# First full version of the adaLN-conditioned low-rank layer with a block-routed FFN: five hand-synchronised engine streams, float32r high/low splits and a rotating staging buffer

A Trainium2 kernel in raw Bass, reviewed for correctness before it was run.

## The reference

~~~python
import numpy as np
import jax
import jax.numpy as jnp
def _softmax(x, axis=-1):
    return jax.nn.softmax(x, axis=axis)
def _gelu(x):
    return jax.nn.gelu(x, approximate=True)
def _silu(x):
    return jax.nn.silu(x)
def _sigmoid(x):
    return jax.nn.sigmoid(x)
def _layernorm(x, axis=-1, eps=1e-05):
    m = jnp.mean(x, axis=axis, keepdims=True)
    v = jnp.var(x, axis=axis, keepdims=True)
    return (x - m) / jnp.sqrt(v + eps)
def _scatter_add(tgt, idx, src, axis=0):
    return tgt.at[idx].add(src)
def _segment_sum(src, seg, n):
    return jax.ops.segment_sum(src, seg, n)
kernel_name = 'mk_adaln_ffn_d1_seqx_r2_b56b73'
def setup_inputs(seed: int=0):
    np.random.seed(seed)
    _w = jnp.asarray
    def _rec_inputs():
        import jax
        import jax.numpy as jnp
        _rk = jax.random.key(seed)
        x = -0.0003929 + 0.9999 * jax.random.normal(jax.random.fold_in(_rk, 1), (16, 512, 512), jnp.float32)
        _lenS = 512 - jax.random.randint(jax.random.fold_in(_rk, 7), (16,), 0, max(1, 512 // 4) + 1, jnp.int32)
        _lenS2 = 512 - jax.random.randint(jax.random.fold_in(_rk, 8), (16,), 0, max(1, 512 // 4) + 1, jnp.int32)
        fside_Bx1x1024x16_0 = 0.00222621 + 0.99962 * jax.random.normal(jax.random.fold_in(_rk, 11), (16, 1, 512, 16), jnp.float32)
        cond_1024 = -0.00745576 + 0.997402 * jax.random.normal(jax.random.fold_in(_rk, 12), (16, 512), jnp.float32)
        return (x, fside_Bx1x1024x16_0, cond_1024)
    x, fside_Bx1x1024x16_0, cond_1024 = _rec_inputs()
    def _L0_cond_setup():
        import jax, jax.numpy as jnp
        import numpy as np
        B, F_, IN, OUT, R = (32, 256, 512, 512, 16)
        key = jax.random.key(seed)
        ks = jax.random.split(key, 6)
        x = jax.random.normal(ks[0], (B, F_, IN), dtype=jnp.float32)
        u = jax.random.normal(ks[1], (B, 1, OUT, R), dtype=jnp.float32)
        v = jax.random.normal(ks[2], (B, 1, IN, R), dtype=jnp.float32)
        b = jax.random.normal(ks[3], (B, 1, OUT), dtype=jnp.float32)
        lim = 1.0 / np.sqrt(IN)
        W = jax.random.uniform(ks[4], (OUT, IN), minval=-lim, maxval=lim, dtype=jnp.float32)
        fc_bias = jax.random.uniform(ks[5], (OUT,), minval=-lim, maxval=lim, dtype=jnp.float32)
        return {'x': x, 'u': u, 'v': v, 'b': b, 'W': W, 'fc_bias': fc_bias}
    _L0_cond_all = _L0_cond_setup()
    _L0_cond_in = {k: v for k, v in _L0_cond_all.items() if k in ('W', 'fc_bias')}
    del _L0_cond_all
    def _L0_ffn_setup():
        import jax, jax.numpy as jnp
        import numpy as np
        N_BLOCKS = 16
        BLOCK = 128
        TOP_K = N_BLOCKS // 4
        key = jax.random.key(seed)
        ks = jax.random.split(key, 7)
        D, H = (512, 2048)
        s = lambda k, shape, scale: jax.random.normal(k, shape, dtype=jnp.float32) * scale
        return {'x': s(ks[0], (4, 2048, D), 1.0), 'w_router': s(ks[1], (D, N_BLOCKS), 0.03), 'b_router': s(ks[2], (N_BLOCKS,), 0.01), 'w1': s(ks[3], (H, D), 0.03), 'b1': s(ks[4], (H,), 0.01), 'w2': s(ks[5], (D, H), 0.03), 'b2': s(ks[6], (D,), 0.01)}
    _L0_ffn_all = _L0_ffn_setup()
    _L0_ffn_in = {k: v for k, v in _L0_ffn_all.items() if k in ('w_router', 'b_router', 'w1', 'b1', 'w2', 'b2')}
    del _L0_ffn_all
    return {'x': x, 'fside_Bx1x1024x16_0': fside_Bx1x1024x16_0, 'cond_1024': cond_1024, 'L0_cond_W': _L0_cond_in['W'], 'L0_cond_fc_bias': _L0_cond_in['fc_bias'], 'L0_ffn_w_router': _L0_ffn_in['w_router'], 'L0_ffn_b_router': _L0_ffn_in['b_router'], 'L0_ffn_w1': _L0_ffn_in['w1'], 'L0_ffn_b1': _L0_ffn_in['b1'], 'L0_ffn_w2': _L0_ffn_in['w2'], 'L0_ffn_b2': _L0_ffn_in['b2']}
def reference(x, fside_Bx1x1024x16_0, cond_1024, L0_cond_W, L0_cond_fc_bias, L0_ffn_w_router, L0_ffn_b_router, L0_ffn_w1, L0_ffn_b1, L0_ffn_w2, L0_ffn_b2):
    import jax
    import jax.numpy as jnp
    def _L0_cond_ref(x, u, v, b, W, fc_bias):
        import jax, jax.numpy as jnp
        import numpy as np
        B, F_, IN, OUT, R = (32, 256, 512, 512, 16)
        inch = x.shape[-1]
        r = v.shape[-1]
        z1 = jnp.einsum('bfi,bir->bfr', x, v[:, 0]) / inch
        z = jnp.einsum('bfr,bor->bfo', z1, u[:, 0]) / r
        y = jnp.einsum('bfi,oi->bfo', x, W) + fc_bias + z + b
        return jax.nn.gelu(y, approximate=False)
    def _L0_ffn_ref(x, w_router, b_router, w1, b1, w2, b2):
        import jax, jax.numpy as jnp
        import numpy as np
        N_BLOCKS = 16
        BLOCK = 128
        TOP_K = N_BLOCKS // 4
        orig_shape = x.shape
        D = orig_shape[-1]
        xf = x.reshape(-1, D)
        prob = jax.nn.softmax(xf @ w_router + b_router, axis=-1)
        _, idx = jax.lax.top_k(prob, TOP_K)
        mask = (idx[:, :, None] == jnp.arange(N_BLOCKS)[None, None, :]).any(axis=1)
        mask = mask.astype(x.dtype)
        w1b = w1.reshape(N_BLOCKS, BLOCK, D)
        b1b = b1.reshape(N_BLOCKS, BLOCK)
        w2b = jnp.transpose(w2.reshape(D, N_BLOCKS, BLOCK), (1, 2, 0))
        h = jax.nn.relu(jnp.einsum('nd,ebd->neb', xf, w1b) + b1b[None])
        y = jnp.einsum('neb,ebd,ne->nd', h, w2b, mask)
        y = y + b2[None, :]
        return y.reshape(orig_shape)
    x = x + _L0_ffn_ref(_L0_cond_ref(x, fside_Bx1x1024x16_0, fside_Bx1x1024x16_0, cond_1024[:, None, :], L0_cond_W, L0_cond_fc_bias), L0_ffn_w_router, L0_ffn_b_router, L0_ffn_w1, L0_ffn_b1, L0_ffn_w2, L0_ffn_b2)
    return x
_drawn_inputs = setup_inputs
def setup_inputs(seed=0):
    import zlib
    import numpy as np
    out = dict(_drawn_inputs(seed))
    spreads = {}
    factors = {'L0_ffn_b1': 8.0, 'L0_ffn_b2': 5.677}
    for name, (base, spread) in spreads.items():
        noise = np.random.default_rng([zlib.crc32(name.encode()), seed]).standard_normal(out[name].shape)
        drawn = base * np.exp(spread * noise) if base else spread * noise
        out[name] = jnp.asarray(drawn.astype(out[name].dtype))
    for name, factor in factors.items():
        out[name] = (out[name] * factor).astype(out[name].dtype)
    return out
~~~

## The kernel

A first version; none has passed the check yet.

The kernel computes `x + FFN(GELU(...))` for 16 batches of 512 tokens with features on partitions. The low-rank term is folded into the first weight per batch. Matmul operands are split into float32r high and low parts to recover near-fp32 accuracy, which keeps the top-4 routing faithful. Top-4 block masks become rows of zero or a huge bf16 value, broadcast over partitions and applied with a `min` before the ReLU. One static order drives the tensor engine, and a derived order drives loads, ScalarE and VectorE so that consecutive batches overlap.

~~~python
from contextlib import ExitStack
import concourse.bass as bass
from concourse import mybir
P = 128
NT = 16
D = 512
NE = 16
KC = D // P
NTOK = 512
TOPK = 4
NSTAGE = 4
NBANK = 4
NHB = 3
ALU = mybir.AluOpType
ACT = mybir.ActivationFunctionType
AX = mybir.AxisListType
F32 = mybir.dt.float32
F32R = mybir.dt.float32r
BF16 = mybir.dt.bfloat16
LOWRANK_SCALE = 1.0 / (512 * 16)
KEEP = 3.3895313892515355e38
HI, LO = 0, 1
def tensor_order():
    out = [("we", 0, k) for k in range(KC)] + [("W", 0, c) for c in range(KC)]
    out += [("r", 0), ("lt", 0), ("f1", 0, 0), ("mt", 0), ("f1", 0, 1)]
    for t in range(NT):
        more = t + 1 < NT
        for e in range(12):
            out.append(("f1", t, e + 2))
            if more and 3 <= e + 2 <= 6:
                out.append(("we", t + 1, e - 1))
            out.append(("f2", t, e))
        if more:
            out += [("f1", t, 14), ("f1", t, 15)]
            out += [("W", t + 1, c) for c in range(KC)]
            out += [("f2", t, 12), ("r", t + 1), ("f2", t, 13), ("lt", t + 1), ("f2", t, 14),
                    ("f1", t + 1, 0), ("f2", t, 15), ("mt", t + 1), ("f1", t + 1, 1)]
        else:
            out += [("f1", t, 14), ("f2", t, 12), ("f1", t, 15), ("f2", t, 13), ("f2", t, 14), ("f2", t, 15)]
    return out
def side_order(order):
    out = [("F", 0)]
    for g in order:
        kind, t = g[0], g[1]
        if kind == "f2":
            if g[2] == 15:
                out.append(("y", t))
            continue
        if kind == "f1":
            e = g[2]
            if e == 0:
                continue
            if t == 0 and e + 1 < NE:
                out.append(("ws", e + 1))
            out.append(g)
            if t + 1 < NT:
                if e == 2:
                    out.append(("F", t + 1))
                if 7 <= e <= 10:
                    out.append(("x", t + 1, e - 7))
            if e != 15 or t + 1 == NT:
                out.append(("relu", t, e))
            continue
        if kind == "W" and t == 0 and g[2] == 0:
            out += [("x", 0, k) for k in range(KC)] + [("ws", 0)]
        out.append(g)
        if kind == "W" and g[2] == KC - 1 and t > 0:
            out.append(("relu", t - 1, 15))
        if kind == "r" and t == 0:
            out.append(("ws", 1))
        if kind == "mt":
            out += [("f1", t, 0), ("relu", t, 0)]
    return out
def stage_order(side):
    out = []
    for g in side:
        if g[0] == "F":
            out.append(g)
        elif g[0] == "we":
            out.append(g)
        elif g[0] == "x":
            out.append(g)
        elif g[0] == "ws":
            out += [("ws", g[1], 0), ("ws", g[1], 1)]
        elif g[0] == "y":
            out += [("y", g[1], c) for c in range(KC)]
    return out
def adaln_ffn(nc, xT, fT, condT, wT, fcT, wrT, br, w1T, b1T, w2T, b2T, outT):
    order = tensor_order()
    side = side_order(order)
    stage = stage_order(side)
    slot_of = {g: n for n, g in enumerate(stage)}
    banked = [g for g in order if g[0] != "f2"]
    bank_of = {g: n for n, g in enumerate(banked)}
    with ExitStack() as ctx:
        def sb(name, shape, dt):
            return ctx.enter_context(nc.sbuf_tensor(name, shape, dt))
        def sem(name):
            return ctx.enter_context(nc.semaphore(name))
        w1s = sb("w1s", [P, NE, 2, D], F32R)
        w2s = sb("w2s", [P, NE, 2, D], F32R)
        wls = sb("wls", [P, KC, 2, D], F32R)
        xs = sb("xs", [P, KC, 2, NTOK], F32R)
        gs = sb("gs", [P, KC, 2, NTOK], F32R)
        hs = sb("hs", [P, NHB, 2, NTOK], F32R)
        fa = sb("fa", [P, D], F32R)
        fb = sb("fb", [P, D], F32R)
        wrs = sb("wrs", [P, KC, 2 * NE], F32R)
        stg = sb("stg", [P, NSTAGE, D], F32)
        tv = sb("tv", [P, 2, NTOK], F32)
        tg = sb("tg", [P, 2, NTOK], F32)
        lgT = sb("lgT", [2 * NE, NTOK], F32)
        mrow = sb("mrow", [NE, NTOK], BF16)
        mflat = sb("mflat", [P, 4, NTOK], BF16)
        mbc = sb("mbc", [P, 2, NTOK], BF16)
        idb = sb("idb", [P, P], BF16)
        fold = sb("fold", [2 * NE, NE], F32)
        fcb = sb("fcb", [P, KC], F32)
        cnd = sb("cnd", [P, NT, KC], F32)
        gbias = sb("gbias", [P, NT, KC], F32)
        b1c = sb("b1c", [P, NE], F32)
        b2c = sb("b2c", [P, KC], F32)
        brc = sb("brc", [2 * NE, 1], F32)
        wrf = sb("wrf", [P, KC, NE], F32)
        lmax = sb("lmax", [P, 4], F32)
        lsub = sb("lsub", [P, 4, NE], F32)
        lexp = sb("lexp", [P, 4, NE], F32)
        lsum = sb("lsum", [P, 4], F32)
        lrec = sb("lrec", [P, 4], F32)
        prob = sb("prob", [P, 4, NE + 4], F32)
        top = sb("top", [P, 4, 8], F32)
        rep = sb("rep", [P, 4, NE + 4], F32)
        keep = sb("keep", [P, 4, NE], BF16)
        yb = [ctx.enter_context(nc.psum_tensor(f"yb{c}", [P, NTOK], F32)) for c in range(KC)]
        wb = [ctx.enter_context(nc.psum_tensor(f"wb{c}", [P, NTOK], F32)) for c in range(NBANK)]
        s_ld = [sem(f"s_ld{n}") for n in range(NSTAGE)]
        s_st = [sem(f"s_st{n}") for n in range(NSTAGE)]
        s_cld = sem("s_cld")
        s_z = sem("s_z")
        s_bz = sem("s_bz")
        s_cst = sem("s_cst")
        s_gb = sem("s_gb")
        s_wrh = sem("s_wrh")
        s_wrl = sem("s_wrl")
        p_we, p_W, p_r, p_lt, p_mt = (sem(n) for n in ("p_we", "p_W", "p_r", "p_lt", "p_mt"))
        p_f1, p_f2, p_y = (sem(n) for n in ("p_f1", "p_f2", "p_y"))
        a_fa, a_fb, a_wh, a_xh, a_sh = (sem(n) for n in ("a_fa", "a_fb", "a_wh", "a_xh", "a_sh"))
        a_gel, a_relu, a_exp, a_mrow = (sem(n) for n in ("a_gel", "a_relu", "a_exp", "a_mrow"))
        v_fl, v_wa, v_wl, v_xl, v_sl = (sem(n) for n in ("v_fl", "v_wa", "v_wl", "v_xl", "v_sl"))
        v_gh, v_gl, v_t, v_l, v_lg = (sem(n) for n in ("v_gh", "v_gl", "v_t", "v_l", "v_lg"))
        v_mx, v_sub, v_k, v_keep, v_y = (sem(n) for n in ("v_mx", "v_sub", "v_k", "v_keep", "v_y"))
        g_bc = sem("g_bc")
        d_mask = sem("d_mask")
        def f2_done(t, e):
            if e == 15:
                return p_y, 4 * (t + 1)
            return p_f2, 15 * t + e + 1
        def bank_read(g):
            kind, t = g[0], g[1]
            if kind == "we":
                return v_wa, 4 * t + g[2] + 1
            if kind == "W":
                return a_gel, 4 * t + g[2] + 1
            if kind == "r":
                return v_lg, t + 1
            if kind == "lt":
                return v_sub, t + 1
            if kind == "mt":
                return a_mrow, t + 1
            return v_t, 16 * t + g[2] + 1
        def stage_read(n):
            g = stage[n]
            kind, t = g[0], g[1]
            if kind == "F":
                return v_fl, 3 * (t + 1)
            if kind == "we":
                return v_wl, 4 * t + g[2] + 1
            if kind == "x":
                return v_xl, 4 * t + g[2] + 1
            if kind == "ws":
                return v_sl, 2 * t + g[2] + 1
            return s_st[n % NSTAGE], 16 * len([m for m in range(n % NSTAGE, n + 1, NSTAGE) if stage[m][0] == "y"])
        def bank(g):
            return wb[bank_of[g] % NBANK]
        def piece(g):
            return stg[:, slot_of[g] % NSTAGE, :]
        def piece_in(g):
            n = slot_of[g]
            return s_ld[n % NSTAGE], 16 * (n // NSTAGE + 1)
        def waiter(eng):
            seen = {}
            def wait(pair):
                s, v = pair
                if v > 0 and seen.get(s.name, 0) < v:
                    seen[s.name] = v
                    eng.wait_ge(s, v)
            return wait
        block = ctx.enter_context(nc.Block())
        @block.sync
        def _(sp):
            wait = waiter(sp)
            def source(g):
                kind = g[0]
                if kind == "F":
                    return fT[g[1]]
                if kind == "we":
                    return wT[g[2]]
                if kind == "ws":
                    return (w1T, w2T)[g[2]][g[1]]
                return xT[g[1], g[2]]
            def load(n):
                if n >= NSTAGE:
                    wait(stage_read(n - NSTAGE))
                sp.dma_start(stg[:, n % NSTAGE, :], source(stage[n])).then_inc(s_ld[n % NSTAGE], 16)
            def store(n):
                _, t, c = stage[n]
                wait((v_y, 4 * t + c + 1))
                sp.dma_start(outT[t, c], stg[:, n % NSTAGE, :]).then_inc(s_st[n % NSTAGE], 16)
            for n in range(len(stage)):
                if n >= NSTAGE and stage[n - NSTAGE][0] == "y":
                    store(n - NSTAGE)
                load(n)
            for n in range(len(stage) - NSTAGE, len(stage)):
                store(n)
            for n in range(NSTAGE):
                mine = len([m for m in range(n, len(stage), NSTAGE) if stage[m][0] == "y"])
                sp.wait_ge(s_st[n], 16 * mine)
        @block.gpsimd
        def _(pool):
            wait = waiter(pool)
            pool.memset(idb[:, :], 0.0).then_inc(s_z, 1)
            pool.memset(fold[:, :], 0.0).then_inc(s_z, 1)
            wait((s_z, 2))
            pool.affine_select(out=idb[:, :], in_=idb[:, :], compare_op=ALU.not_equal, fill=1.0,
                               base=0, pattern=[[-1, P]], channel_multiplier=1).then_inc(s_cst, 1)
            pool.affine_select(out=fold[:, :], in_=fold[:, :], compare_op=ALU.not_equal, fill=1.0,
                               base=0, pattern=[[-1, NE]], channel_multiplier=1).then_inc(s_z, 1)
            wait((s_z, 3))
            pool.affine_select(out=fold[:, :], in_=fold[:, :], compare_op=ALU.not_equal, fill=1.0,
                               base=-NE, pattern=[[-1, NE]], channel_multiplier=1).then_inc(s_cst, 1)
            for i in range(NT * NE):
                t, e = divmod(i, NE)
                wait((d_mask, 64 * (t + 1)))
                if i >= 2:
                    wait((v_t, i - 1))
                q = 32 * (e // 4)
                pool.partition_broadcast(mbc[:, i % 2, :], mflat[q:q + 1, e % 4, :]).then_inc(g_bc, 1)
        @block.scalar
        def _(act):
            wait = waiter(act)
            for dst, src in ((fcb[:, :], fcT), (cnd[:, :, :], condT), (b1c[:, :], b1T), (b2c[:, :], b2T),
                             (wrf[:, :, :], wrT)):
                act.dma_start(dst, src).then_inc(s_cld, 16)
            wait((s_bz, 1))
            act.dma_start(brc[0:NE, :], br).then_inc(s_cld, 16)
            wait((s_cld, 96))
            act.activation(wrs[:, :, 0:NE], wrf[:, :, :], ACT.Copy).then_inc(s_wrh, 1)
            for g in side:
                kind, t = g[0], g[1]
                if kind == "F":
                    wait(piece_in(g))
                    wait((p_we, 4 * t))
                    act.activation(fa[:, :], piece(g), ACT.Copy).then_inc(a_fa, 1)
                    act.activation(fb[0:64, :], piece(g)[0:64, :], ACT.Copy).then_inc(a_fb, 1)
                elif kind == "we":
                    wait((v_wa, 4 * t + g[2] + 1))
                    wait((p_W, 4 * t))
                    act.activation(wls[:, g[2], HI, :], piece(g), ACT.Copy).then_inc(a_wh, 1)
                elif kind == "x":
                    wait(piece_in(g))
                    wait((p_W, 4 * t))
                    act.activation(xs[:, g[2], HI, :], piece(g), ACT.Copy).then_inc(a_xh, 1)
                elif kind == "ws":
                    for j, w in enumerate((w1s, w2s)):
                        wait(piece_in(("ws", t, j)))
                        act.activation(w[:, t, HI, :], piece(("ws", t, j)), ACT.Copy).then_inc(a_sh, 1)
                elif kind == "W":
                    n = 4 * t + g[2]
                    wait((s_gb, 1))
                    wait((v_gl, n - 1))
                    wait((p_W, n + 1))
                    act.activation(tg[:, n % 2, :], bank(g)[:, :], ACT.Gelu,
                                   bias=gbias[:, t, g[2]:g[2] + 1]).then_inc(a_gel, 1)
                elif kind == "lt":
                    wait((v_sub, t + 1))
                    act.activation(lexp[:, :, :], lsub[:, :, :], ACT.Exp).then_inc(a_exp, 1)
                elif kind == "mt":
                    wait((p_mt, t + 1))
                    wait((d_mask, 64 * t))
                    act.activation(mrow[:, :], bank(g)[0:NE, :].bitcast(BF16)[:, 0:NTOK], ACT.Copy).then_inc(a_mrow, 1)
                    wait((g_bc, NE * t))
                    wait((a_mrow, t + 1))
                    for j in range(4):
                        act.dma_start(mflat[0:97:32, j, :], mrow[j:13 + j:4, :]).then_inc(d_mask, 16)
                elif kind == "relu":
                    i = NE * t + g[2]
                    wait((v_t, i + 1))
                    if i >= NHB:
                        wait(f2_done(*divmod(i - NHB, NE)))
                    act.activation(hs[:, i % NHB, HI, :], tv[:, i % 2, :], ACT.Relu).then_inc(a_relu, 1)
        @block.vector
        def _(dve):
            wait = waiter(dve)
            chain = [0]
            def step(ins):
                chain[0] += 1
                ins.then_inc(v_k, 1)
                wait((v_k, chain[0]))
            dve.memset(brc[:, :], 0.0).then_inc(s_bz, 1)
            step(dve.memset(prob[:, :, :], -1.0))
            wait((s_cld, 96))
            dve.tensor_tensor(gbias[:, :, :], cnd[:, :, :],
                              fcb[:, :].unsqueeze(1).broadcast_to([P, NT, KC]), ALU.add).then_inc(s_gb, 1)
            wait((s_wrh, 1))
            dve.tensor_tensor(wrs[:, :, NE:2 * NE], wrf[:, :, :], wrs[:, :, 0:NE].bitcast(F32),
                              ALU.subtract).then_inc(s_wrl, 1)
            for g in side:
                kind, t = g[0], g[1]
                if kind == "F":
                    src = piece(g)
                    wait(piece_in(g))
                    wait((a_fb, t + 1))
                    dve.tensor_tensor(fb[64:128, :], src[64:128, :], fa[64:128, :].bitcast(F32),
                                      ALU.subtract).then_inc(v_fl, 1)
                    dve.tensor_tensor(fa[32:64, :], src[32:64, :], fa[32:64, :].bitcast(F32),
                                      ALU.subtract).then_inc(v_fl, 1)
                    wait((v_fl, 3 * t + 1))
                    dve.tensor_tensor(fa[96:128, :], src[96:128, :], fa[96:128, :].bitcast(F32),
                                      ALU.subtract).then_inc(v_fl, 1)
                elif kind == "we":
                    n = 4 * t + g[2]
                    wait((p_we, n + 1))
                    wait(piece_in(g))
                    dve.scalar_tensor_tensor(piece(g), bank(g)[:, :], LOWRANK_SCALE, piece(g),
                                             ALU.mult, ALU.add).then_inc(v_wa, 1)
                    wait((a_wh, n + 1))
                    dve.tensor_tensor(wls[:, g[2], LO, :], piece(g), wls[:, g[2], HI, :].bitcast(F32),
                                      ALU.subtract).then_inc(v_wl, 1)
                elif kind == "x":
                    wait((a_xh, 4 * t + g[2] + 1))
                    dve.tensor_tensor(xs[:, g[2], LO, :], piece(g), xs[:, g[2], HI, :].bitcast(F32),
                                      ALU.subtract).then_inc(v_xl, 1)
                elif kind == "ws":
                    for j, w in enumerate((w1s, w2s)):
                        wait((a_sh, 2 * t + j + 1))
                        dve.tensor_tensor(w[:, t, LO, :], piece(("ws", t, j)), w[:, t, HI, :].bitcast(F32),
                                          ALU.subtract).then_inc(v_sl, 1)
                elif kind == "W":
                    n = 4 * t + g[2]
                    wait((a_gel, n + 1))
                    wait((p_f1, NE * t))
                    dve.tensor_copy(gs[:, g[2], HI, :], tg[:, n % 2, :]).then_inc(v_gh, 1)
                    wait((v_gh, n + 1))
                    dve.tensor_tensor(gs[:, g[2], LO, :], tg[:, n % 2, :], gs[:, g[2], HI, :].bitcast(F32),
                                      ALU.subtract).then_inc(v_gl, 1)
                elif kind == "r":
                    wait((p_r, t + 1))
                    dve.tensor_scalar(lgT[:, :], bank(g)[0:2 * NE, :], brc[:, 0:1], None, ALU.add).then_inc(v_lg, 1)
                elif kind == "lt":
                    lg = bank(g)[:, 0:4 * NE].rearrange("p (q e) -> p q e", q=4)
                    wait((p_lt, t + 1))
                    dve.tensor_reduce(lmax[:, :], lg, AX.X, ALU.max).then_inc(v_mx, 1)
                    wait((v_mx, t + 1))
                    dve.tensor_tensor(lsub[:, :, :], lg, lmax[:, :].unsqueeze(2).broadcast_to([P, 4, NE]),
                                      ALU.subtract).then_inc(v_sub, 1)
                    wait((a_exp, t + 1))
                    step(dve.tensor_reduce(lsum[:, :], lexp[:, :, :], AX.X, ALU.add))
                    step(dve.reciprocal(lrec[:, :], lsum[:, :]))
                    step(dve.tensor_tensor(prob[:, :, 0:NE], lexp[:, :, :],
                                           lrec[:, :].unsqueeze(2).broadcast_to([P, 4, NE]), ALU.mult))
                    for q in range(4):
                        last = dve.max(top[:, q, :], prob[:, q, 0:NE])
                        if q < 3:
                            chain[0] += 1
                            last.then_inc(v_k, 1)
                    step(last)
                    step(dve.memset(top[:, :, TOPK:8], -1.0))
                    for q in range(4):
                        last = dve.match_replace(rep[:, q, :], top[:, q, :], prob[:, q, :], -2.0)
                        if q < 3:
                            chain[0] += 1
                            last.then_inc(v_k, 1)
                    step(last)
                    dve.tensor_scalar(keep[:, :, :], rep[:, :, 0:NE], -1.5, KEEP,
                                      ALU.is_lt, ALU.mult).then_inc(v_keep, 1)
                elif kind == "f1":
                    i = NE * t + g[2]
                    wait((p_f1, i + 1))
                    wait((g_bc, i + 1))
                    wait((v_l, i - 1))
                    dve.scalar_tensor_tensor(tv[:, i % 2, :], bank(g)[:, :], b1c[:, g[2]:g[2] + 1],
                                             mbc[:, i % 2, :], ALU.add, ALU.min).then_inc(v_t, 1)
                elif kind == "relu":
                    i = NE * t + g[2]
                    wait((a_relu, i + 1))
                    dve.scalar_tensor_tensor(hs[:, i % NHB, LO, :], tv[:, i % 2, :], 0.0,
                                             hs[:, i % NHB, HI, :].bitcast(F32), ALU.max,
                                             ALU.subtract).then_inc(v_l, 1)
                elif kind == "y":
                    for c in range(KC):
                        src = piece(("y", t, c))
                        wait(piece_in(("y", t, c)))
                        wait((p_y, 4 * t + c + 1))
                        dve.scalar_tensor_tensor(src, yb[c][:, :], b2c[:, c:c + 1], src,
                                                 ALU.add, ALU.add).then_inc(v_y, 1)
        @block.tensor
        def _(pe):
            wait = waiter(pe)
            def split3(out, pairs):
                n = 3 * len(pairs)
                terms = [(w(HI), x(HI)) for w, x in pairs] + [(w(LO), x(HI)) for w, x in pairs]
                terms += [(w(HI), x(LO)) for w, x in pairs]
                for j, (w, x) in enumerate(terms):
                    last = pe.matmul(out, w, x, start=(j == 0), stop=(j == n - 1))
                return last
            for g in order:
                kind, t = g[0], g[1]
                if kind != "f2":
                    n = bank_of[g]
                    if n >= NBANK:
                        wait(bank_read(banked[n - NBANK]))
                    out = bank(g)
                if kind == "we":
                    k = g[2]
                    wait((v_fl, 3 * (t + 1)))
                    wait((a_fb, t + 1))
                    pe.matmul(out[:, :], fa[:, k * P:(k + 1) * P], fb[:, :], start=True, stop=True).then_inc(p_we, 1)
                elif kind == "W":
                    c = g[2]
                    wait((v_wl, 4 * (t + 1)))
                    wait((v_xl, 4 * (t + 1)))
                    split3(out[:, :], [
                        (lambda h, k=k: wls[:, k, h, c * P:(c + 1) * P], lambda h, k=k: xs[:, k, h, :])
                        for k in range(KC)]).then_inc(p_W, 1)
                elif kind == "r":
                    wait((s_wrl, 1))
                    for j in range(2 * KC):
                        h, k = divmod(j, KC)
                        wait((v_gl, 4 * t + k + 1))
                        last = pe.matmul(out[0:2 * NE, :], wrs[:, k, :], gs[:, k, h, :],
                                         start=(j == 0), stop=(j == 2 * KC - 1))
                    last.then_inc(p_r, 1)
                elif kind == "lt":
                    wait((s_cst, 2))
                    wait((v_lg, t + 1))
                    for q in range(4):
                        last = pe.matmul(out[:, q * NE:(q + 1) * NE], lgT[:, q * P:(q + 1) * P], fold[:, :],
                                         start=True, stop=True)
                    last.then_inc(p_lt, 1)
                elif kind == "mt":
                    wait((v_keep, t + 1))
                    for q in range(4):
                        last = pe.transpose(out[0:NE, :].bitcast(BF16)[:, q * P:(q + 1) * P], keep[:, q, :],
                                            idb[:, :])
                    last.then_inc(p_mt, 1)
                elif kind == "f1":
                    e = g[2]
                    wait((v_gl, 4 * (t + 1)))
                    wait((v_sl, 2 * (e + 1)))
                    split3(out[:, :], [
                        (lambda h, k=k: w1s[:, e, h, k * P:(k + 1) * P], lambda h, k=k: gs[:, k, h, :])
                        for k in range(KC)]).then_inc(p_f1, 1)
                else:
                    e = g[2]
                    i = NE * t + e
                    hb = hs[:, i % NHB, :, :]
                    wait((a_relu, i + 1))
                    for c in range(KC):
                        if e == 0:
                            wait((v_y, 4 * (t - 1) + c + 1))
                        wait((v_l, i + 1))
                        for j, (a, b) in enumerate(((HI, HI), (LO, HI), (HI, LO))):
                            last = pe.matmul(yb[c][:, :], w2s[:, e, a, c * P:(c + 1) * P], hb[:, b, :],
                                             start=(e == 0 and j == 0), stop=(e == NE - 1 and j == 2))
                        if e == NE - 1:
                            last.then_inc(p_y, 1)
                    if e < NE - 1:
                        last.then_inc(p_f2, 1)
def kernel(**inputs):
    import numpy as _np
    import concourse.bacc as _bacc
    from concourse import mybir as _mybir
    from concourse.bass_utils import run_bass_kernel_spmd as _run
    a = {k: _np.asarray(v) for k, v in inputs.items()}
    def lay(v):
        return _np.ascontiguousarray(v)
    f = _np.zeros((16, 4, 32, 512), a["fside_Bx1x1024x16_0"].dtype)
    f[:, :, 0:16, :] = a["fside_Bx1x1024x16_0"][:, 0].transpose(0, 2, 1)[:, None]
    arrays = {
        "xT": lay(a["x"].transpose(0, 2, 1).reshape(16, 4, 128, 512)),
        "fT": f.reshape(16, 128, 512),
        "condT": lay(a["cond_1024"].reshape(16, 4, 128).transpose(2, 0, 1)),
        "wT": lay(a["L0_cond_W"].transpose(1, 0).reshape(4, 128, 512)),
        "fcT": lay(a["L0_cond_fc_bias"].reshape(4, 128).transpose(1, 0)),
        "wrT": lay(a["L0_ffn_w_router"].reshape(4, 128, 16).transpose(1, 0, 2)),
        "br": lay(a["L0_ffn_b_router"].reshape(16, 1)),
        "w1T": lay(a["L0_ffn_w1"].reshape(16, 128, 4, 128).transpose(0, 3, 2, 1).reshape(16, 128, 512)),
        "b1T": lay(a["L0_ffn_b1"].reshape(16, 128).transpose(1, 0)),
        "w2T": lay(a["L0_ffn_w2"].transpose(1, 0).reshape(16, 128, 512)),
        "b2T": lay(a["L0_ffn_b2"].reshape(4, 128).transpose(1, 0)),
    }
    nc = _bacc.Bacc("TRN2", target_bir_lowering=False, num_devices=1, dynamic_dma_scratch_size=1024)
    args = [nc.dram_tensor(n, v.shape, _mybir.dt.from_np(v.dtype), kind="ExternalInput").ap()
            for n, v in arrays.items()]
    args.append(nc.dram_tensor("outT", (16, 4, 128, 512), _mybir.dt.float32, kind="ExternalOutput").ap())
    adaln_ffn(nc, *args)
    r = _run(nc, [arrays], core_ids=[0])
    return _np.ascontiguousarray(r.results[0]["outT"].reshape(16, 512, 512).transpose(0, 2, 1))
~~~

## The check

The check is the build for the chip, then a run in the instruction-level simulator with its race detector on. The run must end, and the outputs must be finite and agree with the reference within bounds. The ways it can end:

A. it passes
B. a data race: two accesses to the same memory (SBUF, PSUM or DRAM) that nothing orders, a PSUM bank conflict among them
C. a semaphore race: a wait that different increments can meet, or an increment or clear that is not ordered with a wait and can change what the wait sees
D. deadlock or hang: instructions wait on each other for ever, whether the build finds the cycle, the simulator stops, or the run times out
E. NaN or inf turns up in an output or on the way
F. wrong values: finite, but they differ from the reference by more than the check allows
G. a read of memory that was never written or still holds another tile's data, or an access out of bounds
H. the build refuses the kernel: no space, an operand or instruction that the hardware rules do not allow, or a check of the builder such as low-precision accumulation
I. the chip stops the program with an error

## The review, before the run

**Staging slots.** `slot_of` follows `stage`, which is filtered from `side`, so consumption order equals load order. `load(n)` waits on `stage_read(n - NSTAGE)`. The ScalarE reads are covered transitively: DVE waits `a_fb`, `a_wh`, `a_xh` or `a_sh` before the increment that frees the slot. A y slot is reloaded only after its store reaches `s_st`. Each `s_ld` has one load in flight, so 16·(n//4+1) is unambiguous. The last four entries are y(15,0..3), as the tail loop assumes.

**Work banks.** PE waits `bank_read(banked[n - NBANK])`, and each kind names its last reader. Around a tile change, f1(t+1,0) waits for GELU of W2, mt for W3, f1(t+1,1) for `v_lg`, and f1(t+1,2) for `v_sub`. ScalarE and DVE never both read a bank within one use of it. `yb[c]` restarts only after `v_y ≥ 4(t-1)+c+1`.

**hs, tv, mbc, tg.**
- `hs` slot i%3 is rewritten after `f2_done(i-3)`. The count 15t+e+1, or `p_y` 4(t+1) for e=15, matches the increments.
- `tv` waits `v_l ≥ i-1`, so relu i-2 is done on both engines.
- `mbc` waits `v_t ≥ i-1`, and `tg` waits `v_gl ≥ n-1`. Both are right for two slots.

**gs, xs, wls, fa, fb.**
- `gs` is overwritten after `p_f1 ≥ 16t`, which also covers the earlier router matmul by PE order.
- `xs` and `wls` wait `p_W ≥ 4t`.
- `fa` waits `p_we ≥ 4t`. The in-place low part of `fa[96:128]` waits `v_fl ≥ 3t+1`, after `fb` has read its high part.

**Same-engine hazards on DVE.** The router chain goes through `step`, and the four `max` and `match_replace` calls are all counted in `chain`. `rep` and `keep` reuse is ordered through PE, ScalarE, the mask DMA and `g_bc`.

**Deadlock.** The tight spot is relu(t,15). It needs f2(t,12), which PE issues after W(t+1,3). Both side engines place that relu after W(t+1,3), so it resolves. relu(t,14) needs only f2(t,11), issued before f1(t,14). y(t) needs f2(t,15), whose inputs are earlier in the side order. Weight pieces ws(e+1) precede f1(0,e) on DVE, so PE never starves.

**Semaphores with several increments.** `s_cld` is awaited only at 96, for six DMAs. `d_mask` is awaited at 64 per tile, and ScalarE waits the old total before rewriting `mrow`. `s_z` and `s_cst` come from one engine.

**Space.** The SBUF tensors total about 225,364 bytes per partition against 229,376. With a 1,024-byte DMA scratch, nearly 3 KB remain. PSUM uses exactly eight banks.

**Layouts.** `w1T`, `w2T`, `wT`, `xT` and the output transpose agree with the matmul indexing. `f` repeats each factor over four 32-row groups, giving hi·hi, lo·hi, hi·lo and lo·lo. `fold` adds logit rows e and e+16.

**Numerics.** `KEEP` is the largest finite bf16, so mask multiply, transpose and copy stay finite. The -1 pads absorb the four unused `match_replace` values. The splits drop only lo·lo terms, so a routing flip should be rare. Several `start=True` matmuls share the `lt` bank, but nothing accumulates between them. The Trainium skill's PSUM page says such a start clears bits, not data.

**Least trust.** The mask path: `mflat[0:97:32, j, :]` with `mrow[j:13 + j:4, :]` is a partition-strided DMA, and `partition_broadcast` reads from partitions 32, 64 and 96. The indices agree, since e=4m+j lands at partition 32m, column block j. A builder limit there would refuse the kernel, and a source fixed at partition 0 would give wrong masks for e≥4. Positional arguments of `tensor_reduce` and `match_replace` are a lesser doubt.

A 0.62, B 0.05, C 0.04, D 0.03, E 0.01, F 0.10, G 0.03, H 0.11, I 0.01

Forecast: A

## The result

The version passed the check.

## Why

The run ended with finite outputs that agree with the reference, and the race detector raised nothing. No earlier try and no run with a part left out is shown. The orderings below are therefore read from the code, and every slip is marked not run.

**Mask path.**
- `mflat[0:97:32, j, :]` takes rows j, j+4, j+8 and j+12 of `mrow`. Row e = 4m + j therefore lands on partition 32m, block j. Pool reads it back with `q = 32 * (e // 4)` and `e % 4`.
- The build accepted this form. Had the broadcast read partition 0 for every q, blocks 4 to 15 would have carried the masks of blocks 0 to 3, and the values would differ (not run).
- Four DMAs add 64 per tile, and Pool waits for `64 * (t + 1)`. The next tile's four are issued only after `wait((g_bc, NE * t))`, so a later tile cannot fill an earlier count. That wait repeats an order ScalarE already has: relu(t-1,15), earlier in its stream, waits for `v_t` ≥ 16t, and DVE waits for `g_bc` ≥ 16t before it raises that count.

**Place of f1(t,0) on the side engines.** PE issues f1(t,0) before mt(t), but `side_order` emits `("f1", t, 0), ("relu", t, 0)` after mt. Suppose relu(t,0) stood before mt on ScalarE. It would wait for `v_t`, which DVE raises only after `g_bc`, and `g_bc` needs `d_mask`. The `d_mask` DMAs would come later in the same ScalarE stream, so the engine would wait for itself (not run).

**Second weights.** f2 has no wait of its own for `w2s`. It is covered because f1(t,e) precedes f2(t,e) on PE and f1 does `wait((v_sl, 2 * (e + 1)))`. DVE raises `v_sl` to 2e+2 only after the low part of `w2s[:, e]`. A wait of 2e+1 would itself cover `w1s` alone. In tile 0, f2(0,e) up to e = 14 would then rest on the wait of a later f1 that stands ahead of it on PE, and f2(0,15) on DVE raising `v_l` for relu(0,15) after its ws(15) step (not run).

**Low-rank factors.** `fb[64:128]` must read the high part in `fa[96:128]` before that range becomes the low part in place. `wait((v_fl, 3 * t + 1))` orders the two; the fb subtraction is the first of three increments per tile. `a_fa` is incremented but never waited on. DVE and PE wait for `a_fb`, which the next ScalarE instruction raises, so `fa` rests on ScalarE finishing in order. The detector raised nothing here.

**Buffer depths.** The waits at v_t ≥ i−1 for `mbc`, v_l ≥ i−1 for `tv` and v_gl ≥ n−1 for `tg` each name the use two steps back, which fits two slots. `hs` waits for f2 three steps back, which fits `NHB = 3`.

**Space.** The tensors take 225,364 of 229,376 bytes per partition. The Trainium skill's page "SBUF — State Buffer" counts a 16 KiB descriptor scratch, which would leave about 208 KiB. The kernel fits because of `dynamic_dma_scratch_size=1024`; at 16 KiB it would not (not run).

**Numbers.**
- `KEEP` is the largest finite bf16. An infinity would meet a zero in `ALU.is_lt, ALU.mult` and give NaN (not run).
- `brc` is zeroed and `br` loaded into its first 16 rows only, so `fold` adds the router bias once.

**Not settled.** The evidence does not show how far the values stayed from the bounds, whether any near-tied token was routed differently, or which waits are stricter than needed.

## On a chip

The pass leaves open whether GELU and exp on a chip come close enough to the simulated ones that near-tied top-4 choices stay the same. The Trainium skill's page "ScalarE: Activation LUTs" gives exp a generation budget of 400 ULP and a maximum error of 165 measured over inputs in [1,2). Nothing shown ran on a chip.

## The review in hindsight

The forecast was right. The deciding step was to match each wait to the last reader of its slot with counts, for example `hs` against 15t+e+1 and `gs` against `p_f1 ≥ 16t`, and to add up SBUF to 225,364 bytes. The place of least trust held no fault: the review worked out that e = 4m + j lands at partition 32m, and the pass settles the builder limit it left open.

Three gaps did not change the result. The review called relu(t,15) "the tight spot", but f2(t,12) needs only relu(t,12), and W(t+1,0..3) on PE do not wait for their own GELUs. Placing relu(t,15) before those GELUs would delay work without closing a cycle. The order that does matter, f1(t,0) and relu(t,0) after mt, was not examined.

The review also passed over the missing `w2s` wait in f2 and the unused `a_fa`. Both are closed by code order, but each needed a line.

"The splits drop only lo·lo terms" fits `split3` and the f2 loop. The router loop over h, and the factor groups the review itself listed, keep that term.

## What to carry to other kernels

In a hand-synchronised kernel, check operands that have no wait of their own: find the earlier instruction on the same engine whose wait covers them, and check that its count reaches the last increment needed. Where side engines follow an order derived from another engine's, look at each entry that was moved and ask whether its wait depends on work later in the same stream. When SBUF is nearly full, add every tensor and the descriptor scratch in bytes.
